# A change to a kernel

A Trainium2 kernel in raw Bass. Each change is traced through the code before it is run; then its result is given, and at the end why.

## The inputs

From the reference program:

~~~python
kernel_name = 'mk_perceiver_d2_seqx_r8_c82c2b'
~~~

The reference program's inputs, by name, type and shape:

~~~text
x: float32 [128, 32, 128]
ctx_768: float32 [128, 257, 96]
L0_xattn_Wq: float32 [128, 1024]
L0_xattn_Wk: float32 [96, 1024]
L0_xattn_Wv: float32 [96, 1024]
L0_xattn_Wo: float32 [1024, 128]
L0_xattn_bo: float32 [128]
L0_attn_Wq: float32 [128, 16, 64]
L0_attn_Wk: float32 [128, 16, 64]
L0_attn_Wv: float32 [128, 16, 64]
L0_attn_Wo: float32 [16, 64, 128]
L0_attn_proj: float32 [64, 64]
L0_attn_W1: float32 [128, 512]
L0_attn_b1: float32 [512]
L0_attn_W2: float32 [512, 128]
L0_attn_b2: float32 [128]
L0_attn_ln1_g: float32 [128]
L0_attn_ln1_b: float32 [128]
L0_attn_ln2_g: float32 [128]
L0_attn_ln2_b: float32 [128]
L0_ffn_gate_w: float32 [8, 128]
L0_ffn_w1: float32 [8, 128, 128]
L0_ffn_b1: float32 [8, 128]
L0_ffn_w2: float32 [8, 128, 128]
L0_ffn_b2: float32 [8, 128]
L0_ffn_w3: float32 [8, 128, 128]
L0_ffn_b3: float32 [8, 128]
L0_ffn_sw1: float32 [256, 128]
L0_ffn_sw2: float32 [256, 128]
L0_ffn_sw3: float32 [128, 256]
L1_xattn_q_w: float32 [128, 128]
L1_xattn_q_b: float32 [128]
L1_xattn_kv_w: float32 [96, 256]
L1_xattn_kv_b: float32 [256]
L1_xattn_proj_w: float32 [128, 128]
L1_xattn_proj_b: float32 [128]
L1_attn_Wq: float32 [128, 128]
L1_attn_Wk: float32 [128, 128]
L1_attn_Wv: float32 [128, 128]
L1_attn_Wo: float32 [128, 128]
L1_attn_bo: float32 [128]
L1_ffn_gate_w: float32 [32, 128]
L1_ffn_expert_gate: float32 [32, 64, 128]
L1_ffn_expert_up: float32 [32, 64, 128]
L1_ffn_expert_down: float32 [32, 128, 64]
L1_ffn_shared_gate_w: float32 [64, 128]
L1_ffn_shared_up_w: float32 [64, 128]
L1_ffn_shared_down_w: float32 [128, 64]
~~~

## The kernel

This version passes the check below. Parts that the changes do not touch are left out, as marked.

~~~python
from contextlib import ExitStack
import numpy as np
import concourse.bass as bass
from concourse import mybir
F32 = mybir.dt.float32
F32R = mybir.dt.float32r
ACT = mybir.ActivationFunctionType
ALU = mybir.AluOpType
AX = mybir.AxisListType
B, N, D = 128, 32, 128
P = 128
T = B * N // P
SEQ = P // N
C, CA = 96, 97
NK = 257
H = 16
# ... lines 17 to 26 left out
def at(ap, t):
    return ap[:, bass.ds(t, 1), :].rearrange("p t n -> p (t n)")
class Chain:
    def __init__(self, eng, sem, per_tile):
        self.eng, self.sem, self.per, self.base, self.n = eng, sem, per_tile, 0, 0
# ... lines 32 to 42 left out
        sb = lambda n, s: ctx.enter_context(nc.sbuf_tensor(n, s, F32))
# ... lines 44 to 46 left out
        self.half = sb("half", [P, 5, T])
        self.var_eps = sb("var_eps", [P, T])
        self.std = sb("std", [P, T])
        self.rstd = sb("rstd", [P, T])
        self.ident = sb("ident", [P, P])
        self.sems = []
        self.ps = ctx.enter_context(nc.psum_tensor("ps", [P, 8, 512], F32))
# ... lines 54 to 60 left out
def add_to_x_and_count(nc, k, chain, t, psum, bias, xs=None):
    xt = at(k.x, t)
# ... lines 63 to 95 left out
def stage_xattn(nc, k, w, ctx_q, ctx_k, ctx_l, last_mask, scratch, next_loads, x_dram, ident):
    name = "l0"
    with ExitStack() as ctx:
        sb = lambda n, s: ctx.enter_context(nc.sbuf_tensor(f"{name}_{n}", s, F32))
# ... lines 100 to 105 left out
        ps = k.ps
        made, a_sb, ua_sb, uv_sb = sem("made"), sem("a_sb"), sem("ua_sb"), sem("uv_sb")
# ... lines 108 to 112 left out
        scale = DH0 ** -0.5
# ... lines 114 to 128 left out
        S_B, T_B, A_B, O_B, X_AT = 0, 4, 6, 7, NQ * P
        ln, xn_ok, xt_mm, xt_sb = sem("ln"), sem("xn_ok"), sem("xt_mm"), sem("xt_sb")
        q_mm, q_sb, s_mm, nm_ok = sem("q_mm"), sem("q_sb"), sem("s_mm"), sem("nm_ok")
# ... lines 132 to 330 left out
        def _(dve):
# ... lines 332 to 338 left out
            def maxima(u, par):
                dve.wait_ge(s_mm, u + 1)
                for half in range(2):
                    nc.vector.tensor_reduce(nmax[:, par, 2 * half:2 * half + 2],
                                            ps[:, S_B + 2 * half:S_B + 2 * half + 2, 0:NK], AX.X, ALU.max,
                                            negate=True).then_inc(nm_ok, 1)
# ... lines 345 to 358 left out
            def tile(t, j, fills, first=False, x_after=True, last=False):
                chain.tile(0 if first else 2 * t - 2)
                for b in range(SEQ):
# ... lines 362 to 372 left out
                    if first and b == 0:
                        dve.wait_ge(made, 5)
# ... lines 375 to 390 left out
            for t in range(T):
# ... lines 392 to 394 left out
                nc.vector.bn_stats(at(k.stats, t), at(k.x, t)).then_inc(counted, 1)
# ... lines 396 to 401 left out
            dve.wait_ge(made, 3)
# ... lines 403 to 405 left out
            dve.wait_ge(made, 4)
# ... lines 407 to 415 left out
        def _(act):
            def exps(u, par):
                for hg in range(HG):
                    if hg % 2 == 0:
                        act.wait_ge(nm_ok, 2 * u + hg // 2 + 1)
                    nc.scalar.activation(probs[:, par, hg, :], ps[:, S_B + hg, 0:NK], ACT.Exp,
                                         bias=nmax[:, par, hg:hg + 1], accum_out=den[:, par, hg:hg + 1]
# ... lines 423 to 428 left out
            def queries(n, j, i):
                act.wait_ge(q_mm, n + 1)
# ... lines 431 to 433 left out
            def tile(t, j, fills, first=False, x_after=True, last=False):
                for b in range(SEQ):
# ... lines 436 to 440 left out
                    if first and b == 0:
                        act.wait_ge(made, 5)
# ... lines 443 to 445 left out
                    nc.scalar.copy(pT[:, 0, :], ps[:, T_B, :]).then_inc(pt_a, 1)
            act.wait_ge(made, 1)
# ... lines 448 to 454 left out
            act.wait_ge(made, 2)
# ... lines 456 to 462 left out
            act.wait_ge(made, 4)
# ... lines 464 to 490 left out
def stage_heads(nc, k, w, ctx_t, ctx_l, last_mask, scratch, next_loads):
    name = "l1"
    with ExitStack() as ctx:
        sb = lambda n, s: ctx.enter_context(nc.sbuf_tensor(f"{name}_{n}", s, F32))
        sem = lambda n: k.sem(f"{name}_{n}")
        ps = k.ps
        scale = DH1 ** -0.5
        ka, va, wq = sb("ka", [CA, D]), sb("va", [CA, D]), sb("wq", [P, D])
# ... lines 499 to 503 left out
        with ExitStack() as prep:
# ... lines 505 to 509 left out
            made, v_ok, masked = psem("made"), psem("v_ok"), psem("masked")
# ... lines 511 to 527 left out
            def _(pe):
                pe.wait_ge(w_in, 16 * len(loads))
                nc.tensor.matmul(ps[:, 0, 0:B], va[:, :], ctxl[:, :], start=True, stop=True).then_inc(made, 1)
                nc.tensor.matmul(ps[:, 1, 0:B], ka[:, :], ctxl[:, :], start=True, stop=True).then_inc(made, 1)
                pe.wait_ge(masked, 1)
                pe.wait_ge(v_ok, 1)
                for g in range(4):
                    nc.tensor.matmul(ps[:, 4 + g, :], vlast[:, :], wohm[:, HG * g:HG * g + HG, :],
                                     start=True, stop=True).then_inc(made, 1)
            @block.scalar
            def _(act):
                act.wait_ge(made, 1)
                nc.scalar.copy(vlast[:, :], ps[:, 0, 0:B]).then_inc(v_ok, 1)
                act.wait_ge(made, 2)
                nc.scalar.copy(klast[:, :], ps[:, 1, 0:B])
                for g in range(4):
                    act.wait_ge(made, 3 + g)
                    nc.scalar.copy(W[:, HG * g:HG * g + HG, :], ps[:, 4 + g, :].rearrange("p (c n) -> p c n", c=HG))
        K_W, V_AT = NK - 1, NK
# ... lines 547 to 549 left out
        shift = sb("shift", [P, T])
# ... lines 551 to 560 left out
        S_B, T_B, KV_B, O_B = 0, 4, 6, 7
        X_AT, Q_AT, OUT_AT = 0, P, 2 * P
        ln, sh_ok, xn_ok, xt_mm, xt_sb = sem("ln"), sem("sh_ok"), sem("xn_ok"), sem("xt_mm"), sem("xt_sb")
        q_mm, q_sb, qbd_ok, kl_ok = sem("q_mm"), sem("q_sb"), sem("qbd_ok"), sem("kl_ok")
# ... lines 565 to 606 left out
        def _(pe):
            def turn_x(t):
                pe.wait_ge(xn_ok, t + 1)
                nc.tensor.transpose(ps[:, T_B, X_AT:X_AT + P], xn[:, :], k.ident[:, :]).then_inc(xt_mm, 1)
            def queries(t):
                pe.wait_ge(xt_sb, t + 1)
                nc.tensor.matmul(ps[:, T_B, Q_AT:Q_AT + P], wq[:, :], xnT[:, :], start=True, stop=True).then_inc(q_mm, 1)
# ... lines 614 to 628 left out
            def turn_probs(v, b):
                pe.wait_ge(norm_ok, v + 1)
                for kt in range(2):
                    for hg in range(HG):
                        last_i = nc.tensor.transpose(ps[:, T_B + kt, hg * P:hg * P + P],
                                                     probs[:, b, hg, kt * P:kt * P + P], k.ident[:, :])
# ... lines 635 to 644 left out
            def out(t, j):
# ... lines 646 to 652 left out
                nc.tensor.matmul(ps[:, T_B, OUT_AT:OUT_AT + D], last_bd[:, :, :].rearrange("p b n -> p (b n)"),
                                 at(last_w, t), start=False, stop=True).then_inc(out_mm, 1)
# ... lines 655 to 708 left out
        def _(dve):
            def maxima(v, b, half):
                dve.wait_ge(s_mm, v + 1)
                nc.vector.tensor_reduce(nmax[:, b, 2 * half:2 * half + 2],
                                        ps[:, S_B + 2 * half:S_B + 2 * half + 2, 0:NK], AX.X, ALU.max,
                                        negate=True).then_inc(nm_ok, 1)
# ... lines 715 to 724 left out
            def residual(t):
                dve.wait_ge(out_mm, t + 1)
                xt = at(k.x, t)
                nc.vector.tensor_tensor(xt, ps[:, T_B, OUT_AT:OUT_AT + D], xt, ALU.add).then_inc(x_ok, 1)
            def count(t):
                dve.wait_ge(x_ok, t + 1)
                nc.vector.nop(nofuse=True)
                nc.vector.bn_stats(at(k.stats, t), at(k.x, t))
# ... lines 733 to 752 left out
            nc.vector.scalar_tensor_tensor(shift[:, :], k.mean[:, :], -1.0, k.rstd[:, :], ALU.mult,
# ... lines 754 to 762 left out
        def _(act):
            def normal(t):
                nc.scalar.activation(xn[:, :], at(k.x, t), ACT.Identity, bias=shift[:, bass.ds(t, 1)],
                                     scale=k.rstd[:, bass.ds(t, 1)]).then_inc(xn_ok, 1)
            def turned(t):
                act.wait_ge(xt_mm, t + 1)
                nc.scalar.copy(xnT[:, :], ps[:, T_B, X_AT:X_AT + P]).then_inc(xt_sb, 1)
            def query(t):
                act.wait_ge(q_mm, t + 1)
                nc.scalar.activation(qT[:, :], ps[:, T_B, Q_AT:Q_AT + P], ACT.Identity, bias=qbs[:, 0:1],
                                     scale=scale).then_inc(q_sb, 1)
            def exps(v, b, half):
                act.wait_ge(nm_ok, 2 * v + half + 1)
                for hg in (2 * half, 2 * half + 1):
                    nc.scalar.activation(probs[:, b, hg, :], ps[:, S_B + hg, 0:NK], ACT.Exp,
                                         bias=nmax[:, b, hg:hg + 1], accum_out=den[:, b, hg:hg + 1]
                                         ).then_inc(exp_ok, 1)
            def store_kv(v, b, j):
                act.wait_ge(kv_mm, v + 1)
                both = kv[:, j, b, 0:2 * NK].rearrange("p (a c) -> p a c", c=NK)[:, :, 0:K_W]
                nc.scalar.copy(both, ps[:, KV_B, :].rearrange("p (a c) -> p a c", a=2)).then_inc(kv_sb, 1)
            def store_o(v, b, j):
                act.wait_ge(o_mm, v + 1)
                nc.scalar.copy(oT[:, j, :, b, :], ps[:, O_B, 0:P].rearrange("p (h n) -> p h n", h=HG)).then_inc(o_sb, 1)
# ... lines 787 to 817 left out
        def _(pool):
            def last_keys(t, j):
                nc.gpsimd.tensor_copy(kv[:, j, :, K_W:NK], klast[:, bass.ds(SEQ * t, SEQ)][:, :, None]).then_inc(kl_ok, 1)
# ... lines 821 to 861 left out
def stage_performer(nc, k, bufs, kept):
    dn = float(DH0) ** -0.25
    with ExitStack() as ctx:
        sb = lambda n, s: ctx.enter_context(nc.sbuf_tensor(f"enc_{n}", s, F32))
        ps = k.ps
        res = sb("res", [P, T, D])
        negmx = sb("negmx", [P, 1])
        NF = FF // P
        w1, w2, b1, rows = [bufs[n] for n in ("w1", "w2", "b1", "rows")]
        with ExitStack() as att:
            sb = lambda n, s: att.enter_context(nc.sbuf_tensor(f"enc_{n}", s, F32))
            sbr = lambda n, s: att.enter_context(nc.sbuf_tensor(f"enc_{n}", s, F32R))
# ... lines 874 to 876 left out
            xs = sbr("xs", [P, T, 2, P])
            shift = sb("shift", [P, T])
            W_Q, W_DQ, W_K, W_DK, W_V = range(5)
            NG = T // 4
# ... lines 881 to 894 stand in the diff
                    "q_mm qsq_ok dq_ok dq_mm mx_ok cc_ok sub_ok eq_ok k_mm ksq_ok dk_ok dk_mm subk_ok ek_ok v_mm "
                    "va_ok tq_mm qf_ok tk_mm kf_ok s_mm den_ok rd_ok p_ok pt_ok o_mm at_ok wo_mm xr_ok res_ok xt_ok").split()]
            wqT, wkT, projT = [bufs[n] for n in ("wqT", "wkT", "projT")]
            ones, allmax = sb("ones", [1, P]), sb("allmax", [1, 1])
            tops, rowmax = sb("tops", [P, T]), sb("rowmax", [P, 1])
            dash = sb("dash", [P, 2, 1024])
# ... lines 901 to 907 stand in the diff
                                 "ev_ok max_ok one_ok fin").split()]
            X_B, PAIRS = 6, (0, 4, 2)
            made_half = lambda n, par: ps[:, 2 * n + par, :].rearrange("p (c m) -> p c m", m=DH0)
            wide_half = lambda w, par: wide[:, w, :].rearrange("p (c r m) -> p r c m", r=2, m=DH0)[:, par]
            group_of = lambda m, g: xs[:, 4 * g:4 * g + 4, m, :]
            four = lambda ap: ap.rearrange("p (t q) -> p t q", t=4)
            block = att.enter_context(nc.Block())
            both = lambda pair: ps[:, pair:pair + 2, :].rearrange("p a b -> p (a b)")
            heads = lambda ap: ap.rearrange("p (h d) -> p h d", h=H)
            s_all = ps[:, BB:BB + 2, 0:256].rearrange("p r (c n) -> p r c n", n=N)
            by_par = lambda ap: ap.rearrange("p (r c) n -> p r c n", r=2)
            @block.sync
            def _(sp):
                def fetch(t, j):
                    sp.dma_start(dash[:, j, :], kept[bass.ds(t, 1), :, :].rearrange("t p n -> p (t n)")
# ... lines 923 to 930 left out
                with sp.Fori(0, T // 2 - 1) as i:
                    for j in range(2):
                        sp.wait_ge(subk_ok, 2 * i + j + 1)
                        fetch(2 * i + j + 2, j)
                for j in range(2):
                    sp.wait_ge(back[j], 8 * T)
# ... lines 937 to 948 stand in the diff
                def dash_weights():
                    for n, wT in ((0, wkT), (1, wqT)):
                        for h in range(H):
                            c, r = h // 2, 64 * (h % 2)
                            last = nc.tensor.matmul(ps[:, 2 * n + h % 2, c * DH0:c * DH0 + DH0], wT[r:r + 64, c, :],
                                                    projT[r:r + 64, :], start=True, stop=True)
                        last.then_inc(made, 1)
                def turn_in(g):
# ... lines 957 to 960 left out
                    for n in range(4):
                        last = nc.tensor.transpose(ps[:, X_B + g % 2, n * P:n * P + P], xn4[:, g % 2, n, :], k.ident[:, :])
                    last.then_inc(xt_mm, 1)
                def features(u):
# ... lines 965 to 967 left out
                        pe.wait_ge(pk_ok, 4)
                    for c in range(2):
                        last = product(nc, ps[:, PAIRS[u % 3] + c, :], [xs[:, u, m, :] for m in range(2)],
                                       [wide[:, 2 * W_DK + m, c * 512:c * 512 + 512] for m in range(2)])
# ... lines 972 to 981 stand in the diff
                        last = product(nc, ps[:, pair + c, :], [xt[:, j, m, :] for m in range(2)],
                                       [wide[:, 2 * w + m, c * 512:c * 512 + 512] for m in range(2)])
                    last.then_inc(sem, 1)
                def turn(pair, src, sem):
                    for c in range(8):
                        last = nc.tensor.transpose(ps[:, pair + c // 4, (c % 4) * P:(c % 4) * P + P],
                                                   src[:, c * P:c * P + P], k.ident[:, :])
                    last.then_inc(sem, 1)
                def scores():
                    for c in range(8):
                        for b in range(SEQ):
                            at_b = c * P + N * b
                            for par in range(2):
                                r = 64 * par
                                last = nc.tensor.matmul(ps[N * b:N * b + N, BB + par, c * N:c * N + N],
# ... lines 997 to 999 left out
                def values(j):
                    for c in range(8):
                        for par in range(2):
                            h = 2 * c + par
                            for b in range(SEQ):
                                r = N * b
                                last = nc.tensor.matmul(ps[64 * par:64 * par + 64, BB + b, c * N:c * N + N],
                                                        va[r:r + N, j, h * DH0:h * DH0 + DH0],
# ... lines 1008 to 1021 stand in the diff
                            last = nc.tensor.matmul(ps[:, BD, 0:D], atT[:, c, :, :].rearrange("p b n -> p (b n)"),
                                                    wo[:, c, :], start=c == 0, stop=c == 7)
# ... lines 1024 to 1035 stand in the diff
                        turn(BD, ek, tk_mm)
                    if has(1):
                        pe.wait_ge(qsq_ok, t + 2)
                        project(BA, W_K, 1 - j, k_mm)
                    if has(0):
                        pe.wait_ge(qf_ok, t + 1)
                        pe.wait_ge(kf_ok, t + 1)
# ... lines 1043 to 1056 stand in the diff
                pe.wait_ge(pk_ok, 2)
                for g in range(NG):
                    pe.wait_ge(xl_ok, g + 1)
                    features(4 * g)
# ... lines 1061 to 1066 left out
                pe.wait_ge(ev_ok, T)
                run(pe, step)
            @block.scalar
            def _(act):
# ... lines 1071 to 1082 stand in the diff
                        nc.scalar.activation(kfT[:, :], both(BD), ACT.Copy, bias=EPS_KERN).then_inc(kf_ok, 1)
                    if has(1):
# ... lines 1085 to 1093 stand in the diff
                                       ps[:, BB:BB + SEQ, 0:256].rearrange("p b (c n) -> p b c n", n=N)).then_inc(at_ok, 1)
                    if has(1):
                        act.wait_ge(subk_ok, t + 2)
                        if not has(0):
                            act.wait_ge(fin, 3)
                        nc.scalar.activation(ek[:, :], ek[:, :], ACT.Exp, bias=negmx[:, 0:1]).then_inc(ek_ok, 1)
                def weights_high(n, w):
                    act.wait_ge(made, n + 1)
                    for par in range(2):
                        nc.scalar.mul(wide_half(2 * w, par), made_half(n, par), dn).then_inc(pk_hi, 1)
                def normal(g):
                    if g > 1:
                        act.wait_ge(xt_mm, g - 1)
                    for n in (2, 3):
                        t = 4 * g + n
                        last = nc.scalar.activation(xn4[:, g % 2, n, :], k.x[:, t, :], ACT.Identity,
                                                    bias=shift[:, t:t + 1], scale=k.rstd[:, t:t + 1])
                    last.then_inc(xa_ok, 1)
                def keep(u):
# ... lines 1113 to 1116 left out
                    nc.scalar.copy(held[u % NH][:, :], both(PAIRS[u % 3])).then_inc(ev_ok, 1)
                def turned(g):
# ... lines 1119 to 1121 left out
                    nc.scalar.copy(xf[:, g % 2, :], ps[:, X_B + g % 2, :]).then_inc(xf_ok, 1)
# ... lines 1123 to 1128 left out
                weights_high(1, W_DQ)
# ... lines 1130 to 1142 left out
                    act.wait_ge(stored[n], 16 * len(range(n, T, NH)))
                run(act, step)
            @block.vector
            def _(dve):
# ... lines 1147 to 1160 stand in the diff
                    dve.wait_ge(dk_ok, t + 1)
                    nc.vector.tensor_tensor(heads(ek[:, :]), heads(dash[:, j, :]),
                                            dk[:, :, None].to_broadcast([P, H, DH0]), ALU.subtract).then_inc(subk_ok, 1)
                def softened(t):
                    dve.wait_ge(s_mm, t + 1)
                    nc.vector.tensor_reduce(by_par(den[:, :, None])[:, :, :, 0], s_all, AX.X, ALU.add).then_inc(den_ok, 1)
# ... lines 1167 to 1174 left out
                def residual(t, j):
                    dve.wait_ge(xr_ok, t + 1)
                    dve.wait_ge(wo_mm, t + 1)
                    nc.vector.tensor_tensor(at(res, t), ps[:, BD, 0:D], xr[:, j, :], ALU.add).then_inc(res_ok, 1)
                def count(t):
                    dve.wait_ge(res_ok, t + 1)
                    nc.vector.nop(nofuse=True)
# ... lines 1182 to 1192 stand in the diff
                        count(t - 1)
# ... lines 1194 to 1199 stand in the diff
                        nc.vector.scalar_tensor_tensor(wide_half(2 * w + 1, par), made_half(n, par), dn,
                                                       wide_half(2 * w, par).bitcast(F32), ALU.mult,
                                                       ALU.subtract).then_inc(pk_ok, 1)
                def normal(g):
                    if g > 1:
                        dve.wait_ge(xt_mm, g - 1)
                    for n in (0, 1):
                        last = normalise(nc, k, xn4[:, g % 2, n, :], 4 * g + n)
                    last.then_inc(xv_ok, 1)
                nc.vector.memset(ones[:, :], 1.0).then_inc(one_ok, 1)
                rstd_dve(nc, k, dve, ln, EPS_LN)
                nc.vector.scalar_tensor_tensor(shift[:, :], k.mean[:, :], -1.0, k.rstd[:, :], ALU.mult,
# ... lines 1212 to 1214 left out
                weights_low(1, W_DQ)
                normal(1)
                normal(2)
                for u in range(T):
                    dve.wait_ge(ev_ok, u + 1)
                    nc.vector.tensor_reduce(tops[:, u:u + 1], held[u % NH][:, :], AX.X, ALU.max).then_inc(max_ok, 1)
                    if u % 4 == 2 and u // 4 < NG - 3:
                        normal(u // 4 + 3)
# ... lines 1223 to 1239 stand in the diff
                    x4 = four(xf[:, g % 2, :])
                    nc.gpsimd.tensor_copy(group_of(0, g), x4).then_inc(xh_ok, 1)
                    pool.wait_ge(xh_ok, g + 1)
                    nc.gpsimd.tensor_tensor(group_of(1, g), x4, group_of(0, g).bitcast(F32), ALU.subtract).then_inc(xl_ok, 1)
# ... lines 1244 to 1248 left out
                for g in range(NG):
                    halve(g)
                    if 1 < g < 5:
                        halve_weights(g - 2, *((W_Q, bufs["wq"]), (W_K, bufs["wk"]), (W_V, bufs["wv"]))[g - 2])
                run(pool, step)
        with ExitStack() as net:
            sb = lambda n, s: net.enter_context(nc.sbuf_tensor(f"net_{n}", s, F32))
            sem = lambda n: k.sem(f"net_{n}")
            PART = 4
            NG = T // PART
            w1g, cols = sb("w1g", [P, FF]), bufs["cols"]
            up_bias, down_bias, b1p = sb("up_bias", [P, NF]), sb("down_bias", [P, NF]), sb("b1p", [P, NF])
            ones = sb("ones", [P, P])
# ... lines 1262 to 1268 left out
            part_of = lambda a, g: a[:, bass.ds(PART * g, PART), :]
# ... lines 1270 to 1274 left out
            def _(pe):
                def turn(g, j):
                    pe.wait_ge(n_ok, PART * g + PART)
                    for n in range(PART):
                        last = nc.tensor.transpose(ps[:, T_B + j, n * P:n * P + P], n4[:, j, n, :], k.ident[:, :])
                    last.then_inc(tr_mm, 1)
# ... lines 1281 to 1293 left out
                def step(g, j, has):
# ... lines 1295 to 1298 left out
                    if has(1):
                        turn(g + 1, 1 - j)
# ... lines 1301 to 1317 left out
                for c in range(NF):
                    last = nc.tensor.matmul(ps[:, Y_B + 1, 0:D], ones[:, :], w2[:, c, :], start=c == 0, stop=c == NF - 1)
                last.then_inc(w_mm, 1)
                pe.wait_ge(set_ok, 2)
                turn(0, 0)
# ... lines 1323 to 1325 left out
            def _(dve):
                nc.vector.memset(ones[:, :], 1.0).then_inc(set_ok, 1)
                nc.vector.tensor_scalar(w1g[:, :], w1[:, :], cols[:, 0:1], None, ALU.mult).then_inc(set_ok, 1)
                rstd_dve(nc, k, dve, ln, EPS_ENC)
                def normal(g, j):
                    for n in range(PART):
                        t = PART * g + n
                        nc.vector.tensor_scalar(n4[:, j, n, :], at(res, t), k.mean[:, bass.ds(t, 1)],
                                                k.rstd[:, bass.ds(t, 1)], ALU.subtract, ALU.mult).then_inc(n_ok, 1)
# ... lines 1335 to 1344 left out
                def count(g):
                    dve.wait_ge(y_ok, g + 1)
                    nc.vector.nop(nofuse=True)
                    for n in range(PART):
                        t = PART * g + n
                        nc.vector.bn_stats(at(k.stats, t), at(res, t))
# ... lines 1351 to 1377 left out
            def _(act):
                rstd_act(nc, k, act, ln)
                def turned(g, j):
                    act.wait_ge(tr_mm, g + 1)
                    nc.scalar.copy(nT[:, j, :], ps[:, T_B + j, :]).then_inc(tr_ok, 1)
                def below(g, c):
# ... lines 1384 to 1386 left out
                    nc.scalar.activation(low[:, c % 2, :], ps[:, U_B + c, :], ACT.Relu, bias=down_bias[:, c:c + 1],
                                         scale=-1.0).then_inc(low_ok, 1)
                def expo(g, c, reused):
# ... lines 1390 to 1392 left out
                    nc.scalar.activation(m[:, c % 2, :], low[:, c % 2, :], ACT.Exp, scale=-1.0).then_inc(m_ok, 1)
# ... lines 1394 to 1410 left out
            def _(pool):
                wide = [P, PART, D]
                def step(g, j, has):
                    if has(0):
                        pool.wait_ge(n_ok, PART * g + PART)
                        r, xs = part_of(res, g), part_of(k.x, g)
# ... lines 1417 to 1421 left out
                        nc.gpsimd.tensor_tensor(xs, xs, rows[:, 4:5, :].to_broadcast(wide), ALU.add)
                groups(step)
        with ExitStack() as end:
            sem = lambda n: k.sem(f"fin_{n}")
            PART = 4
            NG = T // PART
            n4 = end.enter_context(nc.sbuf_tensor("fin_n4", [P, 2, PART, D], F32))
            shift = end.enter_context(nc.sbuf_tensor("fin_shift", [P, T], F32))
# ... lines 1430 to 1432 left out
            def _(act):
                rstd_act(nc, k, act, ln)
                act.wait_ge(sh_ok, 1)
                for g in range(NG):
                    if g > 1:
                        act.wait_ge(x_ok, g - 1)
                    for n in range(PART):
                        t = PART * g + n
                        last = nc.scalar.activation(n4[:, g % 2, n, :], res[:, t, :], ACT.Identity, bias=shift[:, t:t + 1],
                                                    scale=k.rstd[:, t:t + 1])
# ... lines 1443 to 1450 left out
            def _(dve):
                rstd_dve(nc, k, dve, ln, EPS_ENC)
                nc.vector.scalar_tensor_tensor(shift[:, :], k.mean[:, :], -1.0, k.rstd[:, :], ALU.mult,
                                               ALU.mult).then_inc(sh_ok, 1)
                for g in range(NG):
                    dve.wait_ge(g_ok, g + 1)
                    xs = k.x[:, PART * g:PART * g + PART, :]
                    nc.vector.tensor_tensor(xs, n4[:, g % 2, :, :], xs, ALU.add).then_inc(x_ok, 1)
# ... lines 1459 to 1462 left out
def ranked_mask(nc, dve, count, s, gt, eq, lower, mask, n, keep, base):
# ... lines 1464 to 1466 left out
    nc.vector.tensor_tensor(eq, other, mine, ALU.is_equal).then_inc(count, 1)
    dve.wait_ge(count, base + 1)
    nc.vector.tensor_tensor(eq, eq, lower[:, None, :, :].to_broadcast(shape), ALU.mult).then_inc(count, 1)
    dve.wait_ge(count, base + 2)
    nc.vector.tensor_tensor(gt, gt, eq, ALU.add).then_inc(count, 1)
    dve.wait_ge(count, base + 3)
    nc.vector.tensor_reduce(mask, gt, AX.X, ALU.add).then_inc(count, 1)
# ... lines 1474 to 1476 left out
def router_logits(nc, k, ctx, name, gate, gate_in, n_experts, logits, sb, sem):
    xn, xnT = sb("xn_r", [P, 2, D]), sb("xnT_r", [P, 2, P])
    xn_ok, xt_mm, xt_sb, lg_mm = sem("xn_ok_r"), sem("xt_mm_r"), sem("xt_sb_r"), sem("lg_mm")
    ps = k.ps
    def tensor(pe):
        pe.sem_inc(xt_mm, 2)
        pe.sem_inc(lg_mm, 2)
        with pe.Fori(0, T // 2) as i:
            for j in range(2):
                pe.wait_ge(xn_ok, 2 * i + j + 1)
                nc.tensor.transpose(ps[:, j, 0:P], xn[:, j, :], k.ident[:, :]).then_inc(xt_mm, 1)
            for j in range(2):
                pe.wait_ge(xt_sb, 2 * i + j + 1)
                nc.tensor.matmul(logits[:, bass.ds((2 * i + j) * n_experts, n_experts)], xnT[:, j, :], gate,
# ... lines 1491 to 1496 left out
    def scalar(act):
        with act.Fori(0, T // 2) as i:
            for j in range(2):
                act.wait_ge(xt_mm, 2 * i + j + 3)
                act.wait_ge(lg_mm, 2 * i + j + 1)
                nc.scalar.copy(xnT[:, j, :], ps[:, j, 0:P]).then_inc(xt_sb, 1)
    return tensor, vector, scalar, lg_mm
def stage_moe0(nc, k, w):
    ED, NG, G4 = E0 * D, T // 4, 4 * E0
    with ExitStack() as ctx:
        sb = lambda n, s: ctx.enter_context(nc.sbuf_tensor(f"m0_{n}", s, F32))
        sbr = lambda n, s: ctx.enter_context(nc.sbuf_tensor(f"m0_{n}", s, F32R))
        sem = lambda n: k.sem(f"m0_{n}")
        ps = k.ps
# ... lines 1511 to 1515 left out
        wide, bias = sbr("wide", [P, 4, ED]), sbr("bias", [P, 3, ED])
        one, ones = sb("one", [P, P]), sbr("ones", [P, P])
        xs, xt, rt = sbr("xs", [P, T, 2, P]), sbr("xt", [P, 2, 2, P]), sbr("rt", [P, 2, P])
        xn4, xf = sb("xn4", [P, 2, 4, D]), sb("xf", [P, T, P])
        shift, mx = sb("shift", [P, T]), sb("mx", [P, T])
# ... lines 1521 to 1524 left out
        gt, eq, mask = sb("gt", [P, 4, E0, E0]), sb("eq", [P, 4, E0, E0]), sb("mask", [P, 4, E0])
        z, hT, g3, pr = sb("z", [P, ED]), sb("hT", [P, ED]), sb("g3", [P, ED]), sb("pr", [P, ED])
        half, quarter, y = sb("half", [P, 4 * D]), sb("quarter", [P, 2 * D]), sb("y", [P, D])
# ... lines 1528 to 1538 left out
        X_B, L_B, R_B = 0, 2, 4
# ... lines 1540 to 1542 left out
        both = lambda pair: ps[:, pair:pair + 2, :].rearrange("p a b -> p (a b)")
# ... lines 1544 to 1566 left out
        def _(pe):
# ... lines 1568 to 1573 left out
            def wide_up(pair, n, j, s):
                for c in range(2):
# ... lines 1576 to 1580 left out
                    nc.tensor.matmul(out, xt[:, j, 1, :], wide[:, 2 * n, at_c], start=False, stop=True).then_inc(s, 1)
# ... lines 1582 to 1586 left out
            def step(t, i, g, first=False, left=None):
# ... lines 1588 to 1602 left out
                if nxt:
                    pe.wait_ge(xt_ok, t + 2)
# ... lines 1605 to 1643 left out
            pe.wait_ge(xt_ok, 1)
# ... lines 1645 to 1650 left out
        def _(act):
            def normal(g):
                if g > 1:
                    act.wait_ge(xt_mm, g - 1)
                for n in (2, 3):
                    t = 4 * g + n
                    last = nc.scalar.activation(xn4[:, g % 2, n, :], k.x[:, t, :], ACT.Identity, bias=shift[:, t:t + 1],
                                                scale=k.rstd[:, t:t + 1])
                last.then_inc(xa_ok, 1)
            def turned(g):
                act.wait_ge(xt_mm, g + 1)
                nc.scalar.copy(xf[:, 4 * g:4 * g + 4, :], four(X_B + g % 2)).then_inc(xf_ok, 1)
# ... lines 1663 to 1671 left out
            def step(t, i, g, first=False, left=None):
                act.wait_ge(ht_mm, t + 1)
                nc.scalar.copy(hT[:, :], both(HT)).then_inc(ht_ok, 1)
# ... lines 1675 to 1684 left out
            for n, src in enumerate((w1, w3)):
                nc.scalar.copy(wide[:, 2 * n, :], src[:, :]).then_inc(wh_ok, 1)
            for n in range(3):
                nc.scalar.copy(bias[:, n, :], braw[:, n, :]).then_inc(bh_ok, 1)
            act.wait_ge(st, 2)
            nc.scalar.activation(lg[:, :, :], lg[:, :, :], ACT.Exp).then_inc(ex_ok, 1)
            for b in range(2):
                act.wait_ge(rp_mm, b + 1)
                nc.scalar.copy(rpT[:, 4 * b:4 * b + 4, :], four(R_B + b)).then_inc(rp_ok, 1)
# ... lines 1694 to 1697 left out
        def _(dve):
# ... lines 1699 to 1717 left out
            def ties(t0, base):
# ... lines 1719 to 1722 left out
                nc.vector.tensor_tensor(gt[:, :, :, :], gt[:, :, :, :], eq[:, :, :, :], ALU.add).then_inc(rk, 1)
            def ranks(t0, base):
                dve.wait_ge(rk, base + 4)
                nc.vector.tensor_reduce(mask[:, :, :], gt[:, :, :, :], AX.X, ALU.add).then_inc(rk, 1)
# ... lines 1727 to 1733 left out
            def weighed(t):
                dve.wait_ge(x3_mm, 2 * t + 2)
                nc.vector.tensor_tensor(ex(g3[:, :]), ex(both(X3)), col(gain, t), ALU.mult).then_inc(g3_ok, 1)
# ... lines 1737 to 1740 left out
            def step(t, i, g, first=False, left=None):
# ... lines 1742 to 1745 left out
                nc.vector.tensor_tensor(at(k.x, t), ps[:, ZO, 0:D], at(k.x, t), ALU.add).then_inc(x_ok, 1)
# ... lines 1747 to 1754 left out
                nc.vector.tensor_tensor(pr[:, :], both(HT), g3[:, :], ALU.mult).then_inc(pr_ok, 1)
# ... lines 1756 to 1868 left out
def stage_alibi(nc, k, bufs):
    with ExitStack() as ctx:
        sb = lambda n, s: ctx.enter_context(nc.sbuf_tensor(f"al_{n}", s, F32))
        sem = lambda n: k.sem(f"al_{n}")
        ps = k.ps
        wq, wk, wv, wo, bo, alibi, hm4 = bufs
        DA = DH1 + 1
        wqs = sb("wqs", [P, D])
        shift = sb("shift", [P, T])
# ... lines 1878 to 1880 left out
        va = sb("va", [P, 2, H, DA])
# ... lines 1882 to 1889 left out
        S_B, KQ_B, V_B, O_B, X_B = 0, 4, 5, 6, 7
# ... lines 1891 to 1967 left out
        def _(act):
            def normal(t):
                nc.scalar.activation(xn[:, :], at(k.x, t), ACT.Identity, bias=shift[:, bass.ds(t, 1)],
                                     scale=k.rstd[:, bass.ds(t, 1)]).then_inc(xn_ok, 1)
# ... lines 1972 to 1997 left out
        def _(dve):
# ... lines 1999 to 2011 left out
            def residual(t):
                dve.wait_ge(bo_ok, t + 1)
                dve.wait_ge(wo_mm, t + 1)
                xt = at(k.x, t)
                nc.vector.tensor_tensor(xt, ps[:, X_B, W_AT:W_AT + D], xt, ALU.add).then_inc(x_ok, 1)
            def turn(t, j):
                dve.wait_ge(exp_ok, t + 1)
                nc.vector.transpose(pT[:, j, :, :].rearrange("p h n -> p (h n)"),
                                    e[:, :, :].rearrange("p h n -> p (h n)")).then_inc(pt_ok, 1)
# ... lines 2021 to 2046 left out
        def _(pool):
            def step(t, j, has):
                if has(2):
# ... lines 2050 to 2054 left out
                    xt = at(k.x, t + 2)
                    nc.gpsimd.tensor_tensor(xt, xt, bo[:, :], ALU.add).then_inc(bo_ok, 1)
            run(pool, step)
def stage_moe1(nc, k, w):
    UNITS, START = [8, 8, 6, 6, 5], [0, 8, 16, 22, 28]
    NU, NX, NG = len(UNITS), E1 + 1, 8
    COLS = NX * I1
    NCH = E1 // 2 + 1
    RANKED, RANK_OPS = 4, 14
    with ExitStack() as ctx:
        sb = lambda n, s: ctx.enter_context(nc.sbuf_tensor(f"m1_{n}", s, F32))
        sbr = lambda n, s: ctx.enter_context(nc.sbuf_tensor(f"m1_{n}", s, F32R))
        sem = lambda n: k.sem(f"m1_{n}")
        ps = k.ps
        wg, wu, wd = sb("wg", [P, COLS]), sb("wu", [P, COLS]), sb("wd", [P, NCH, D])
        wide = sbr("wide", [P, 4, COLS])
        xs, xt = sbr("xs", [P, T, 2, P]), sbr("xt", [P, 2, 2, P])
        gate, lower = sb("gate", [P, E1]), sb("lower", [P, NG, NG])
        xn4, xf4 = sb("xn4", [P, 2, 4, D]), sb("xf4", [P, 2, 4, P])
        shift = sb("shift", [P, T])
# ... lines 2075 to 2078 left out
        gt, eq = sb("gt", [P, RANKED, NG, NG]), sb("eq", [P, RANKED, NG, NG])
# ... lines 2080 to 2084 left out
        (xt_ok, gu_mm, sg_ok, hh_raw, hh_ok, tr_mm, tr_ok, dn_mm, cb_ok, x_ok) = [sem(n) for n in (
            "xt_ok gu_mm sg_ok hh_raw hh_ok tr_mm tr_ok dn_mm cb_ok x_ok").split()]
        G_B, T_B, ACC = 0, 4, 6
        X_B, L_B = 0, 2
# ... lines 2089 to 2175 left out
        def _(act):
            def normal(g):
                if g > 1:
                    act.wait_ge(xt_mm, g - 1)
                for n in (2, 3):
                    t = 4 * g + n
                    last = nc.scalar.activation(xn4[:, g % 2, n, :], k.x[:, t, :], ACT.Identity, bias=shift[:, t:t + 1],
                                                scale=k.rstd[:, t:t + 1])
# ... lines 2184 to 2452 left out
def layout(v):
# ... lines 2454 to 2515 left out
    both = lambda e, sh: np.concatenate([np.asarray(v[e]).reshape(E1 * I1, D), np.asarray(v[sh])]).T
# ... lines 2517 to 2537 left out
~~~

## The check

Each version is built for the chip and then run in the instruction-level simulator with its race detector on. The run must end, and the outputs must be finite and agree with the reference within bounds. A version can fail by a data race, a semaphore race, a deadlock, NaN or inf, wrong values, a read of memory that it has not written, or a refusal by the build. The simulator fills memory that was never written with NaN and refuses most reads of bytes that still belong to an earlier tile.

## Change 1, to the kernel above

~~~diff
--- before.py
+++ after.py
@@ -881,14 +881,14 @@
             xr = sb("xr", [P, 2, D])
             xt = sbr("xt", [P, 2, 2, P])
             qsq, ksq = sb("qsq", [P, 1024]), sb("ksq", [P, 1024])
-            eq, ek = sb("eq", [P, 1024]), sb("ek", [P, 1024])
+            eq, ek = sb("eq", [P, 2, 1024]), sb("ek", [P, 1024])
             qfT, kfT = sb("qfT", [P, 1024]), sb("kfT", [P, 1024])
             va = sb("va", [P, 2, 1024])
             pr, pT = sb("pr", [P, H, N]), sb("pT", [P, H, N])
             atT = sb("atT", [P, 8, SEQ, N])
             dq, dk, mx, cc = [sb(n, [P, H]) for n in ("dq", "dk", "mx", "cc")]
             den, rden = sb("den", [P, H]), sb("rden", [P, H])
-            BA, BB, BC, BD = 0, 2, 4, 6
+            BA, BB, BD, BC = 0, 2, 4, 6
             (q_mm, qsq_ok, dq_ok, dq_mm, mx_ok, cc_ok, sub_ok, eq_ok, k_mm, ksq_ok, dk_ok, dk_mm, subk_ok, ek_ok, v_mm,
              va_ok, tq_mm, qf_ok, tk_mm, kf_ok, s_mm, den_ok, rd_ok, p_ok, pt_ok, o_mm, at_ok, wo_mm, xr_ok, res_ok, xt_ok) = [
                 sem(n) for n in (
@@ -901,7 +901,7 @@
             held = [qsq, ksq, qfT, kfT, va[:, 0, :], va[:, 1, :]]
             NH = len(held)
             stored, back = [sem(f"stored{n}") for n in range(NH)], [sem(f"back{n}") for n in range(2)]
-            xn4 = eq[:, :].rearrange("p (j n d) -> p j n d", j=2, n=4)
+            xn4 = eq[:, 0, :].rearrange("p (j n d) -> p j n d", j=2, n=4)
             xf = ek[:, :].rearrange("p (j q) -> p j q", j=2)
             (made, pk_hi, pk_ok, ln, sh_ok, halves, xa_ok, xv_ok, xt_mm, xf_ok, xh_ok, xl_ok, d_mm, ev_ok, max_ok, one_ok, fin) = [
                 sem(n) for n in ("made pk_hi pk_ok ln_a sh_ok halves xa_ok_a xv_ok_a xt_mm_a xf_ok_a xh_ok_a xl_ok_a d_mm "
@@ -937,12 +937,12 @@
             def run(eng, step):
                 def within(t):
                     return lambda d: 0 <= t + d < T
-                for t in range(-1, 1):
+                for t in range(-2, 1):
                     step(t, t % 2, within(t), 1)
-                with eng.Fori(0, (T - 2) // 2) as i:
+                with eng.Fori(0, (T - 4) // 2) as i:
                     step(2 * i + 1, 1, lambda d: True, i + 2)
                     step(2 * i + 2, 0, lambda d: True, i + 2)
-                for t in range(T - 1, T + 1):
+                for t in range(T - 3, T + 1):
                     step(t, t % 2, within(t), T // 2)
             @block.tensor
             def _(pe):
@@ -972,10 +972,10 @@
                     last.then_inc(d_mm, 1)
                 def largest_row():
                     pe.wait_ge(fin, 1)
-                    nc.tensor.transpose(ps[0:1, X_B, 0:P], rowmax[:, :], k.ident[:, :]).then_inc(made, 1)
+                    nc.tensor.transpose(ps[0:1, BD, 0:P], rowmax[:, :], k.ident[:, :]).then_inc(made, 1)
                 def largest_all():
                     pe.wait_ge(fin, 2)
-                    nc.tensor.matmul(ps[:, X_B + 1, 0:1], ones[:, :], allmax[:, :], start=True, stop=True).then_inc(made, 1)
+                    nc.tensor.matmul(ps[:, BD + 1, 0:1], ones[:, :], allmax[:, :], start=True, stop=True).then_inc(made, 1)
                     pe.wait_ge(fin, 3)
                 def project(pair, w, j, sem):
                     for c in range(2):
@@ -1008,14 +1008,7 @@
                                                         pT[r:r + N, 8 * par + c, :], start=True, stop=True)
                     last.then_inc(o_mm, 1)
                 def step(t, j, has, turns):
-                    start = has(1) and not has(0)
-                    if has(1):
-                        pe.wait_ge(xt_ok, t + 2)
-                        if has(0):
-                            pe.wait_ge(va_ok, t + 1)
-                        project(BA, W_Q, 1 - j, q_mm)
-                    if start:
-                        largest_row()
+                    start = has(2) and not has(1)
                     if has(-1):
                         pe.wait_ge(at_ok, t)
                         for c in range(8):
@@ -1024,12 +1017,7 @@
                         last.then_inc(wo_mm, 1)
                     if has(0):
                         pe.wait_ge(eq_ok, t + 1)
-                        turn(BB, eq, tq_mm)
-                    if has(1):
-                        project(BC, W_DQ, 1 - j, dq_mm)
-                    if start:
-                        largest_all()
-                    if has(0):
+                        turn(BB, eq[:, j, :], tq_mm)
                         pe.wait_ge(ek_ok, t + 1)
                         if has(-1):
                             pe.wait_ge(res_ok, t)
@@ -1043,14 +1031,25 @@
                         pe.nop(nofuse=True)
                         scores()
                     if has(1):
-                        pe.wait_ge(ksq_ok, t + 2)
-                        project(BA, W_V, 1 - j, v_mm)
+                        pe.wait_ge(sub_ok, t + 2)
+                        project(BC, W_V, 1 - j, v_mm)
+                    if has(2):
+                        pe.wait_ge(xt_ok, t + 3)
+                        if has(1):
+                            pe.wait_ge(ksq_ok, t + 2)
+                        project(BA, W_Q, j, q_mm)
+                    if start:
+                        largest_row()
                     if has(0):
-                        if has(1):
-                            pe.wait_ge(sub_ok, t + 2)
                         pe.wait_ge(pt_ok, t + 1)
                         pe.nop(nofuse=True)
                         values(j)
+                    if has(2):
+                        if has(1):
+                            pe.wait_ge(va_ok, t + 2)
+                        project(BC, W_DQ, j, dq_mm)
+                    if start:
+                        largest_all()
                 dash_weights()
                 turn_in(0)
                 turn_in(1)
@@ -1071,12 +1070,6 @@
                 half = dn * 0.5 ** 0.5
                 def step(t, j, has, turns):
                     if has(0):
-                        nc.scalar.activation(xr[:, j, :], at(k.x, t), ACT.Identity, bias=shift[:, bass.ds(t, 1)],
-                                             scale=k.rstd[:, bass.ds(t, 1)]).then_inc(xr_ok, 1)
-                    if has(1):
-                        act.wait_ge(q_mm, t + 2)
-                        nc.scalar.activation(qsq[:, :], both(BA), ACT.Square, scale=half).then_inc(qsq_ok, 1)
-                    if has(0):
                         act.wait_ge(tq_mm, t + 1)
                         nc.scalar.activation(qfT[:, :], both(BB), ACT.Copy, bias=EPS_KERN).then_inc(qf_ok, 1)
                         act.wait_ge(tk_mm, t + 1)
@@ -1085,9 +1078,18 @@
                         act.wait_ge(k_mm, t + 2)
                         nc.scalar.activation(ksq[:, :], both(BA), ACT.Square, scale=half).then_inc(ksq_ok, 1)
                         act.wait_ge(sub_ok, t + 2)
-                        nc.scalar.activation(eq[:, :], eq[:, :], ACT.Exp).then_inc(eq_ok, 1)
+                        nc.scalar.activation(eq[:, 1 - j, :], eq[:, 1 - j, :], ACT.Exp).then_inc(eq_ok, 1)
+                    if has(0):
+                        nc.scalar.activation(xr[:, j, :], at(k.x, t), ACT.Identity, bias=shift[:, bass.ds(t, 1)],
+                                             scale=k.rstd[:, bass.ds(t, 1)]).then_inc(xr_ok, 1)
+                    if has(1):
                         act.wait_ge(v_mm, t + 2)
-                        nc.scalar.copy(va[:, 1 - j, :], both(BA)).then_inc(va_ok, 1)
+                        nc.scalar.copy(va[:, 1 - j, :], both(BC)).then_inc(va_ok, 1)
+                    if has(2):
+                        if has(1):
+                            act.wait_ge(dq_ok, t + 2)
+                        act.wait_ge(q_mm, t + 3)
+                        nc.scalar.activation(qsq[:, :], both(BA), ACT.Square, scale=half).then_inc(qsq_ok, 1)
                     if has(0):
                         act.wait_ge(o_mm, t + 1)
                         nc.scalar.copy(atT[:, :, :, :].rearrange("p c b n -> p b c n"),
@@ -1147,14 +1149,14 @@
                 def diagonal(out, sq, ready, done, t):
                     dve.wait_ge(ready, t + 1)
                     nc.vector.tensor_reduce(out[:, :], heads(sq[:, :]), AX.X, ALU.add).then_inc(done, 1)
-                def exponent_q(t):
+                def exponent_q(t, j):
                     dve.wait_ge(dq_mm, t + 1)
                     nc.vector.tensor_reduce(mx[:, :], heads(both(BC)), AX.X, ALU.max).then_inc(mx_ok, 1)
                     dve.wait_ge(mx_ok, t + 1)
                     dve.wait_ge(dq_ok, t + 1)
                     nc.vector.tensor_tensor(cc[:, :], dq[:, :], mx[:, :], ALU.add).then_inc(cc_ok, 1)
                     dve.wait_ge(cc_ok, t + 1)
-                    nc.vector.tensor_tensor(heads(eq[:, :]), heads(both(BC)),
+                    nc.vector.tensor_tensor(heads(eq[:, j, :]), heads(both(BC)),
                                             cc[:, :, None].to_broadcast([P, H, DH0]), ALU.subtract).then_inc(sub_ok, 1)
                 def exponent_k(t, j, turns):
                     dve.wait_ge(back[j], 16 * turns)
@@ -1182,11 +1184,9 @@
                     nc.vector.bn_stats(at(k.stats, t), at(res, t))
                 def step(t, j, has, turns):
                     if has(1):
-                        diagonal(dq, qsq, qsq_ok, dq_ok, t + 1)
+                        exponent_q(t + 1, 1 - j)
                     if has(-1):
                         residual(t - 1, 1 - j)
-                    if has(1):
-                        exponent_q(t + 1)
                     if has(0):
                         softened(t)
                     if has(-1):
@@ -1194,6 +1194,8 @@
                     if has(1):
                         diagonal(dk, ksq, ksq_ok, dk_ok, t + 1)
                         exponent_k(t + 1, 1 - j, turns)
+                    if has(2):
+                        diagonal(dq, qsq, qsq_ok, dq_ok, t + 2)
                 def weights_low(n, w):
                     for par in range(2):
                         dve.wait_ge(pk_hi, 2 * n + par + 1)
@@ -1223,17 +1225,17 @@
                 dve.wait_ge(max_ok, T)
                 nc.vector.tensor_reduce(rowmax[:, :], tops[:, :], AX.X, ALU.max).then_inc(fin, 1)
                 dve.wait_ge(made, 3)
-                nc.vector.tensor_reduce(allmax[:, :], ps[0:1, X_B, 0:P], AX.X, ALU.max, negate=True).then_inc(fin, 1)
+                nc.vector.tensor_reduce(allmax[:, :], ps[0:1, BD, 0:P], AX.X, ALU.max, negate=True).then_inc(fin, 1)
                 dve.wait_ge(made, 4)
-                nc.vector.tensor_copy(negmx[:, :], ps[:, X_B + 1, 0:1]).then_inc(fin, 1)
+                nc.vector.tensor_copy(negmx[:, :], ps[:, BD + 1, 0:1]).then_inc(fin, 1)
                 run(dve, step)
             @block.gpsimd
             def _(pool):
                 def step(t, j, has, turns):
-                    if has(1):
-                        if has(-1):
-                            pool.wait_ge(v_mm, t)
-                        nc.gpsimd.tensor_copy(xt[:, 1 - j, :, :], xs[:, bass.ds(t + 1, 1), :, :].rearrange(
+                    if has(2):
+                        if has(0):
+                            pool.wait_ge(v_mm, t + 1)
+                        nc.gpsimd.tensor_copy(xt[:, j, :, :], xs[:, bass.ds(t + 2, 1), :, :].rearrange(
                             "p t m q -> p (t m) q")).then_inc(xt_ok, 1)
                 def halve(g):
                     pool.wait_ge(xf_ok, g + 1)
~~~

### Trace

1. Hunks in order.
   - `eq` grows to `[P, 2, 1024]` (+4096 bytes per partition). `BD` becomes banks 4,5 and `BC` banks 6,7.
   - `xn4` becomes a view of `eq[:, 0, :]`.
   - `run` peels t = -2..0, loops `(T - 4) // 2` times and peels T-3..T.
   - `largest_row` and `largest_all` write BD and BD+1.
   - PE `step`: W_Q and W_DQ move two tiles ahead, W_V goes to BC, and the waits on `xt_ok`, `va_ok`, `ksq_ok`, `sub_ok` move.
   - ACT `step`: new order; `qsq` serves tile t+2 with a `dq_ok` wait; `va` is read from BC.
   - DVE: `exponent_q(t, j)` writes `eq[:, j, :]`; `exponent_q` moves first and the `dq` diagonal last.
   - DVE prologue reads BD and BD+1. Pool copies tile t+2 into `xt[:, j]`.

2. Loop cover. T = 128*32/128 = 32. Peeled -2,-1,0; loop i = 0..13 gives t = 1..28; peeled 29..32. Slots: -2→0, -1→1, 0→0, 1→1, 28→0, 29→1. At t=28 `has(2)` means tile 30, and at t=1 `has(-1)` means tile 0, so "always true" holds. `start` is true only at t=-2. `dq_mm` gets its 32nd increment at t=29, matching `exponent_q(31)` at t=30.

3. `turns`. Tile u in slot u%2 needs `back` = 16*(u//2+1). t=-1 gives u=0 and 1; t=0 gives u=1 and 1; t=2i+1 gives u=2i+2 and i+2; t=2i+2 gives u=2i+3 and i+2; t=29 and 30 give u=30, 31 and 16. All match, and a next fetch into a slot waits for that tile's `subk_ok`.

4. Start at t=-2. Pool copies xs[0] to xt[0], `xt_ok`=1. PE waits 1, writes Q0 to banks 0,1 (`q_mm`=1), waits `fin` 1, transposes into bank 4 (`made`=3), writes DQ0 to banks 6,7, waits `fin` 2, writes bank 5 (`made`=4), waits `fin` 3. DVE supplies the three `fin` values before `run`, waiting on its own `max_ok` T and on `made` 3 and 4, so there is no cycle. ACT writes `qsq` after `q_mm` 1; DVE then forms `dq`.
   Are the banks free? Feature tile 31 used PAIRS[1] = 4,5, and PE passed `pe.wait_ge(ev_ok, T)`. Banks 6,7 held the X_B transposes, whose ACT reads are behind `xf_ok`, then the pool's `xl_ok`, which PE awaited up to 8. During the DVE read of bank 4, PE writes only 6,7. Closed.

5. Does ACT's first write to `qsq` race with a DVE read of `held[0]` (tile 30)? ACT's waits before `run(act, step)` are mostly left out; only the `stored` wait is seen. Inside `step` the first write still follows only `q_mm` 1, as it did before, so the edit removes no ordering there.

6. t=-1. PE waits `qsq_ok` 1, K0 into BA; waits `sub_ok` 1 (DVE `exponent_q(0, 0)` on `dq_mm` 1, `dq_ok` 1); V0 into BC; `xt_ok` 2, `ksq_ok` 1, Q1 into BA; `va_ok` 1, DQ1 into BC. ACT: `k_mm` 1, `sub_ok` 1, `v_mm` 1, `dq_ok` 1, `q_mm` 2, then `subk_ok` 1 and `fin` 3. Every producer comes earlier in its own queue. `eq` slot 0 overwrites `xn4`, whose transposes precede `dq_mm` on PE.

7. Middle trip, t=5 (j=1), as a deadlock test. PE: `at_ok` 5, `eq_ok` 6, `ek_ok` 6 come from ACT step 4. `res_ok` 5 comes from DVE step 5 after `exponent_q(6, 0)`, which needs `dq_mm` 7 (end of PE step 4) and `dq_ok` 7 (end of DVE step 4). `residual(4)` needs `xr_ok` 5 (ACT step 4) and `wo_mm` 5, just issued. Then `qsq_ok` 7 from ACT step 4, `qf_ok`/`kf_ok` 6 after the transposes, `sub_ok` 7, `xt_ok` 8 (pool behind `v_mm` 6), `ksq_ok` 7, `pt_ok` 6 after `s_mm` 6, `va_ok` 7 after `v_mm` 7. ACT waits `q_mm` 8, issued before `values`, then `o_mm` 6, then `subk_ok` 7, for which DVE needs `ksq_ok` 7. No wait returns to its own source.

8. Bank width of `values`. It writes `BB + b` for b in 0..3, SEQ = 4, hence banks 2,3,4,5; ACT reads `ps[:, BB:BB + SEQ...]`. Banks 4,5 are now BD. Is anyone still using them? `kf_ok` t+1 closes ACT's read of the key transposes, and `res_ok` t closes DVE's residual read; both were awaited in the same step. The next BD writer, the output product in step t+1, waits `at_ok` t+1, behind ACT's read. Had BC stayed at 4, the early DQ would have collided; with 6,7 it does not.

9. BA and BC. BA: Q(t+1) read by ACT, `qsq_ok` t+2, K(t+1), `ksq_ok` t+2, Q(t+2). BC: DQ(t+1) read twice by DVE, `sub_ok` t+2, V(t+1) read by ACT, `va_ok` t+2, DQ(t+2). Each overwrite waits for its last reader.

10. The removed `pe.wait_ge(va_ok, t + 1)` before `values`. For t ≤ 30, step t-1 waits `va_ok` t+1. For t=31, step 30 lacks `has(2)`, so 32 is never awaited. Does `values(1)` at t=31 read unfinished `va`? PE waits `ek_ok` 32, set by an ACT exp queued after the tile-31 `va` copy. The Trainium skill's PSUM page calls ScalarE's queue strict FIFO, with updates firing on completion; the kernel's own `last.then_inc(xa_ok, 1)` over two activations needs the same order. Closed indirectly.

11. SBUF reuse.
    - `eq[:, 1 - j]` at step t replaces tile t-1, whose transpose precedes the awaited `dq_mm` t+2.
    - `ek`: PE's transposes precede K's `k_mm` t+2, then `ksq_ok`, `dk_ok`, before DVE writes.
    - `ksq`: ACT waited `subk_ok` t+1 the step before, later than the diagonal's read.
    - `qsq`: the new `dq_ok` t+2 wait orders ACT's overwrite after DVE's read.
    - `dq`: the t+2 diagonal follows the `cc_ok` wait for t+1.
    - `va[:, 1 - j]`: `v_mm` t+2 follows `values` t-1 on PE.
    - `xr[:, j]`: ACT is past `tk_mm` t+1, which followed `res_ok` t, so residual t-2 is done, also at t=31.
    - `xt`: tile t's last product is W_V, `v_mm` t+1, exactly the pool's wait; `xt[:, j]` agrees with PE's W_Q and W_DQ slot j and W_K, W_V slot 1-j.
    - `atT`: rewritten after `o_mm` t+1, later than PE's output product of t-1.

12. Tail. t=29 makes Q31 and DQ31; t=30 makes K31 and V31; t=31 scores; t=32 has only the output product, residual and count. No index passes 31.

13. Legality and space. The Pool copy stays in SBUF; `eq` slices are unit stride; `largest_row` writes one partition of bank 4. The +4 KiB cannot be summed since some allocations and `bufs` are left out.

14. Weighing. The riskiest new access is `values` across banks 4,5, now BD, closed by `pe.wait_ge(res_ok, t)` and the `kf_ok` wait; next is the tile-31 `va` read, closed by `ek_ok` 32 on a FIFO queue. The remaining doubt is the unsummed SBUF growth. The forecast is that the version passes.

Verdict before the run: it passes the check (chance of passing: 86 in 100).

### Result

The version passed the check.

## Why change 1 passed

A near version failed with a data race:

~~~text
PsumBankConflict: PSUM bank conflict (core 0): PE WRITE(ps) and the earlier Activation READ(ps) both use PSUM bank 4, partitions 0-31, and nothing orders them: the earlier instruction is Activation instruction #828 and engine PE is only synchronized with Activation instructions through #825.
Prior Instruction I-4583 : ACT TensorCopy wait:S[enc_v_mm]>=2 out=[dt.float32@enc_va_set+1024:[[2048, 128], [1, 1024]]] in=[dt.float32@ps_set+2048:[[4096, 128], [1, 1024]]]  update:S[enc_va_ok]++1
[cut]
~~~

From that version to this one:

~~~diff
--- before.py
+++ after.py
@@ -889,5 +889,5 @@
             dq, dk, mx, cc = [sb(n, [P, H]) for n in ("dq", "dk", "mx", "cc")]
             den, rden = sb("den", [P, H]), sb("rden", [P, H])
-            BA, BB, BC, BD = 0, 2, 4, 6
+            BA, BB, BD, BC = 0, 2, 4, 6
             (q_mm, qsq_ok, dq_ok, dq_mm, mx_ok, cc_ok, sub_ok, eq_ok, k_mm, ksq_ok, dk_ok, dk_mm, subk_ok, ek_ok, v_mm,
              va_ok, tq_mm, qf_ok, tk_mm, kf_ok, s_mm, den_ok, rd_ok, p_ok, pt_ok, o_mm, at_ok, wo_mm, xr_ok, res_ok, xt_ok) = [
@@ -973,8 +973,8 @@
                 def largest_row():
                     pe.wait_ge(fin, 1)
-                    nc.tensor.transpose(ps[0:1, X_B, 0:P], rowmax[:, :], k.ident[:, :]).then_inc(made, 1)
+                    nc.tensor.transpose(ps[0:1, BD, 0:P], rowmax[:, :], k.ident[:, :]).then_inc(made, 1)
                 def largest_all():
                     pe.wait_ge(fin, 2)
-                    nc.tensor.matmul(ps[:, X_B + 1, 0:1], ones[:, :], allmax[:, :], start=True, stop=True).then_inc(made, 1)
+                    nc.tensor.matmul(ps[:, BD + 1, 0:1], ones[:, :], allmax[:, :], start=True, stop=True).then_inc(made, 1)
                     pe.wait_ge(fin, 3)
                 def project(pair, w, j, sem):
@@ -1226,7 +1226,7 @@
                 nc.vector.tensor_reduce(rowmax[:, :], tops[:, :], AX.X, ALU.max).then_inc(fin, 1)
                 dve.wait_ge(made, 3)
-                nc.vector.tensor_reduce(allmax[:, :], ps[0:1, X_B, 0:P], AX.X, ALU.max, negate=True).then_inc(fin, 1)
+                nc.vector.tensor_reduce(allmax[:, :], ps[0:1, BD, 0:P], AX.X, ALU.max, negate=True).then_inc(fin, 1)
                 dve.wait_ge(made, 4)
-                nc.vector.tensor_copy(negmx[:, :], ps[:, X_B + 1, 0:1]).then_inc(fin, 1)
+                nc.vector.tensor_copy(negmx[:, :], ps[:, BD + 1, 0:1]).then_inc(fin, 1)
                 run(dve, step)
             @block.gpsimd
~~~

The place most easily broken is `values(j)`. It writes `ps[64 * par:64 * par + 64, BB + b, ...]` for four values of b, so banks 2 to 5. PE issues W_V for tile t+1 before it, with the edit into BC, and ACT copies that product with `nc.scalar.copy(va[:, 1 - j, :], both(BC))`. PE waits for that copy (`va_ok`, t+2) only after `values(j)`.

The line that keeps this right is `BA, BB, BD, BC = 0, 2, 4, 6`. It puts the copied product in banks 6 and 7. Banks 4 and 5 belong to BD, whose readers PE has already awaited through `res_ok` and `kf_ok`.

The near version kept BC at 4. Its message names the ACT copy waiting `enc_v_mm` >= 2, reading `ps_set+2048`, which is element 4*512, bank 4, against a PE write on bank 4. The PE instruction is cut from the message; in PE's order only `values` at t=0 writes bank 4 between V of tile 1 and the wait for that copy.

The rule comes from the message and the PSUM page: two engines on one bank and quadrant need an order between them.

The scalar transpose and matmul moved from `X_B` to `BD` because `X_B` is 6, now BC: at the start W_DQ lies there while DVE reads them.

On a chip. No chip run of this version is shown, and a pass in the simulator leaves that open.

The trace in hindsight. The forecast was right. Step 8 decided it, and it foresaw the bank 4 clash. Its "the early DQ would have collided" is true but names the second clash: with BC at 4, DQ of t+2, issued after `values(j)`, would overwrite the `values` output before PE awaits `at_ok`. It left out the first clash, the one in the message: V of t+1, issued before `values(j)` and still being copied by ACT. Step 11's "`dq`: the t+2 diagonal follows the `cc_ok` wait for t+1" holds: `exponent_q(t + 1, 1 - j)` makes that wait earlier in the same step. The pass settles the SBUF growth left open in step 13 and, for the simulator, the start doubt of step 5, which rested on left-out lines. Step 10's closing by ACT order agrees with the run.

To carry over. When a matmul product is issued ahead of another stage, list every bank that stage writes, including those reached by an index such as `BB + b`, and check that each bank's last reader on another engine is awaited before it.
